# Rebalancing of per-tile work between engines: the power-of-two diagonal, the failure count, the last z chunk, the gamma multiply and the fallback flags

A Trainium2 kernel in raw Bass, reviewed for correctness before it was run.

## The reference

~~~python
import numpy as np
import jax
import jax.numpy as jnp
def _softmax(x, axis=-1):
    return jax.nn.softmax(x, axis=axis)
def _gelu(x):
    return jax.nn.gelu(x, approximate=True)
def _silu(x):
    return jax.nn.silu(x)
def _sigmoid(x):
    return jax.nn.sigmoid(x)
def _layernorm(x, axis=-1, eps=1e-05):
    m = jnp.mean(x, axis=axis, keepdims=True)
    v = jnp.var(x, axis=axis, keepdims=True)
    return (x - m) / jnp.sqrt(v + eps)
def _scatter_add(tgt, idx, src, axis=0):
    return tgt.at[idx].add(src)
def _segment_sum(src, seg, n):
    return jax.ops.segment_sum(src, seg, n)
kernel_name = 'mk_prb_d1_jaxref_r4_74323e'
def setup_inputs(seed: int=0):
    np.random.seed(seed)
    _w = jnp.asarray
    def _L0_attn_setup():
        import math
        import jax, jax.numpy as jnp
        import numpy as np
        EMBED_DIM = 512
        NUM_HEADS = 16
        HEAD_DIM = EMBED_DIM // NUM_HEADS
        CHUNK = 128
        RMS_EPS = 1e-05
        def _build_slopes(n):
            def pow2(n):
                start = 2.0 ** (-2.0 ** (-(math.log2(n) - 3)))
                return [start * start ** i for i in range(n)]
            if math.log2(n).is_integer():
                s = pow2(n)
            else:
                closest = 2 ** math.floor(math.log2(n))
                s = pow2(closest) + pow2(2 * closest)[0::2][:n - closest]
            return jnp.asarray(s, dtype=jnp.float32)
        def _rotary(x_BTHD, offset=0):
            T, D = (x_BTHD.shape[1], x_BTHD.shape[-1])
            freq = (1.0 / 1024.0) ** jnp.linspace(0.0, 1.0, D // 4, dtype=jnp.float32)
            freq = jnp.concatenate([freq, jnp.zeros(D // 4, dtype=jnp.float32)])
            t = jnp.arange(offset, offset + T, dtype=jnp.float32)
            theta = t[:, None] * freq[None, :]
            cos = jnp.cos(theta)[None, :, None, :]
            sin = jnp.sin(theta)[None, :, None, :]
            x1, x2 = jnp.split(x_BTHD.astype(jnp.float32), 2, axis=-1)
            y1 = x1 * cos + x2 * sin
            y2 = -x1 * sin + x2 * cos
            return jnp.concatenate([y1, y2], axis=-1).astype(x_BTHD.dtype)
        def _lightning_attn(q, k, v, slopes):
            B, H, T, D = q.shape
            C = CHUNK
            NC = T // C
            r = jnp.exp(-slopes)
            i = jnp.arange(C, dtype=jnp.float32)
            q_decay = r[:, None] ** (i[None, :] + 1.0)
            k_decay = r[:, None] ** (C - 1.0 - i[None, :])
            diff = i[:, None] - i[None, :]
            mask = diff >= 0
            dmask = jnp.where(mask[None], r[:, None, None] ** jnp.where(mask, diff, 0.0)[None], 0.0)
            r_C = r ** float(C)
            def reshape_chunks(x):
                return x.reshape(B, H, NC, C, D).transpose(2, 0, 1, 3, 4)
            qc, kc, vc = (reshape_chunks(q), reshape_chunks(k), reshape_chunks(v))
            def step(kv, qkv):
                qi, ki, vi = qkv
                inter = jnp.einsum('bhcd,bhde->bhce', qi * q_decay[None, :, :, None], kv)
                scores = jnp.einsum('bhcd,bhsd->bhcs', qi, ki) * dmask[None]
                intra = jnp.einsum('bhcs,bhse->bhce', scores, vi)
                kv_new = r_C[None, :, None, None] * kv + jnp.einsum('bhcd,bhce->bhde', ki * k_decay[None, :, :, None], vi)
                return (kv_new, inter + intra)
            kv0 = jnp.zeros((B, H, D, D), dtype=q.dtype)
            _, out = jax.lax.scan(step, kv0, (qc, kc, vc))
            return out.transpose(1, 2, 0, 3, 4).reshape(B, H, T, D)
        def _rms_norm(x, w):
            var = jnp.mean(jnp.square(x), axis=-1, keepdims=True)
            return x * jax.lax.rsqrt(var + RMS_EPS) * w
        key = jax.random.key(seed)
        ks = jax.random.split(key, 6)
        sc = 1.0 / math.sqrt(EMBED_DIM)
        return {'x': jax.random.normal(ks[0], (4, 1024, EMBED_DIM), dtype=jnp.float32), 'Wq': jax.random.normal(ks[1], (EMBED_DIM, EMBED_DIM), dtype=jnp.float32) * sc, 'Wk': jax.random.normal(ks[2], (EMBED_DIM, EMBED_DIM), dtype=jnp.float32) * sc, 'Wv': jax.random.normal(ks[3], (EMBED_DIM, EMBED_DIM), dtype=jnp.float32) * sc, 'Wo': jax.random.normal(ks[4], (EMBED_DIM, EMBED_DIM), dtype=jnp.float32) * sc, 'rms_w': jnp.ones((EMBED_DIM,), dtype=jnp.float32)}
    _L0_attn_in = _L0_attn_setup()
    def _L0_ffn_setup():
        import jax, jax.numpy as jnp
        import numpy as np
        TARGET_SPARSITY = 0.9
        LN_EPS = 1e-05
        def ternary_quant(W):
            scale = jnp.mean(jnp.abs(W))
            q = jnp.clip(jnp.round(W / (scale + 1e-08)), -1.0, 1.0) * scale
            return W + jax.lax.stop_gradient(q - W)
        def layernorm(x, gamma, beta):
            mu = jnp.mean(x, axis=-1, keepdims=True)
            var = jnp.var(x, axis=-1, keepdims=True)
            return (x - mu) * jax.lax.rsqrt(var + LN_EPS) * gamma + beta
        key = jax.random.key(seed)
        ks = jax.random.split(key, 3)
        B, S, D, N = (4, 512, 512, 2048)
        x = jax.random.normal(ks[0], (B, S, D), dtype=jnp.float32)
        W_syn = jax.random.normal(ks[1], (N, D), dtype=jnp.float32) * (1.0 / np.sqrt(D))
        b_syn = jnp.zeros((N,), dtype=jnp.float32)
        W_out = jax.random.normal(ks[2], (D, N), dtype=jnp.float32) * (1.0 / np.sqrt(N))
        b_out = jnp.zeros((D,), dtype=jnp.float32)
        gamma = jnp.ones((D,), dtype=jnp.float32)
        beta = jnp.zeros((D,), dtype=jnp.float32)
        return {'x': x, 'W_syn': W_syn, 'b_syn': b_syn, 'W_out': W_out, 'b_out': b_out, 'gamma': gamma, 'beta': beta}
    _L0_ffn_in = _L0_ffn_setup()
    _d = {'L0_attn_x': _L0_attn_in['x'], 'L0_attn_Wq': _L0_attn_in['Wq'], 'L0_attn_Wk': _L0_attn_in['Wk'], 'L0_attn_Wv': _L0_attn_in['Wv'], 'L0_attn_Wo': _L0_attn_in['Wo'], 'L0_attn_rms_w': _L0_attn_in['rms_w'], 'L0_ffn_W_syn': _L0_ffn_in['W_syn'], 'L0_ffn_b_syn': _L0_ffn_in['b_syn'], 'L0_ffn_W_out': _L0_ffn_in['W_out'], 'L0_ffn_b_out': _L0_ffn_in['b_out'], 'L0_ffn_gamma': _L0_ffn_in['gamma'], 'L0_ffn_beta': _L0_ffn_in['beta']}
    _x0 = _d['L0_attn_x']
    _d['L0_attn_x'] = jax.random.normal(jax.random.fold_in(jax.random.key(seed), 1), (4, 1024, 512), dtype=_x0.dtype)
    del _x0
    return _d
def reference(L0_attn_x, L0_attn_Wq, L0_attn_Wk, L0_attn_Wv, L0_attn_Wo, L0_attn_rms_w, L0_ffn_W_syn, L0_ffn_b_syn, L0_ffn_W_out, L0_ffn_b_out, L0_ffn_gamma, L0_ffn_beta):
    def _L0_attn_ref(x, Wq, Wk, Wv, Wo, rms_w):
        import math
        import jax, jax.numpy as jnp
        import numpy as np
        EMBED_DIM = 512
        NUM_HEADS = 16
        HEAD_DIM = EMBED_DIM // NUM_HEADS
        CHUNK = 128
        RMS_EPS = 1e-05
        def _build_slopes(n):
            def pow2(n):
                start = 2.0 ** (-2.0 ** (-(math.log2(n) - 3)))
                return [start * start ** i for i in range(n)]
            if math.log2(n).is_integer():
                s = pow2(n)
            else:
                closest = 2 ** math.floor(math.log2(n))
                s = pow2(closest) + pow2(2 * closest)[0::2][:n - closest]
            return jnp.asarray(s, dtype=jnp.float32)
        def _rotary(x_BTHD, offset=0):
            T, D = (x_BTHD.shape[1], x_BTHD.shape[-1])
            freq = (1.0 / 1024.0) ** jnp.linspace(0.0, 1.0, D // 4, dtype=jnp.float32)
            freq = jnp.concatenate([freq, jnp.zeros(D // 4, dtype=jnp.float32)])
            t = jnp.arange(offset, offset + T, dtype=jnp.float32)
            theta = t[:, None] * freq[None, :]
            cos = jnp.cos(theta)[None, :, None, :]
            sin = jnp.sin(theta)[None, :, None, :]
            x1, x2 = jnp.split(x_BTHD.astype(jnp.float32), 2, axis=-1)
            y1 = x1 * cos + x2 * sin
            y2 = -x1 * sin + x2 * cos
            return jnp.concatenate([y1, y2], axis=-1).astype(x_BTHD.dtype)
        def _lightning_attn(q, k, v, slopes):
            B, H, T, D = q.shape
            C = CHUNK
            NC = T // C
            r = jnp.exp(-slopes)
            i = jnp.arange(C, dtype=jnp.float32)
            q_decay = r[:, None] ** (i[None, :] + 1.0)
            k_decay = r[:, None] ** (C - 1.0 - i[None, :])
            diff = i[:, None] - i[None, :]
            mask = diff >= 0
            dmask = jnp.where(mask[None], r[:, None, None] ** jnp.where(mask, diff, 0.0)[None], 0.0)
            r_C = r ** float(C)
            def reshape_chunks(x):
                return x.reshape(B, H, NC, C, D).transpose(2, 0, 1, 3, 4)
            qc, kc, vc = (reshape_chunks(q), reshape_chunks(k), reshape_chunks(v))
            def step(kv, qkv):
                qi, ki, vi = qkv
                inter = jnp.einsum('bhcd,bhde->bhce', qi * q_decay[None, :, :, None], kv)
                scores = jnp.einsum('bhcd,bhsd->bhcs', qi, ki) * dmask[None]
                intra = jnp.einsum('bhcs,bhse->bhce', scores, vi)
                kv_new = r_C[None, :, None, None] * kv + jnp.einsum('bhcd,bhce->bhde', ki * k_decay[None, :, :, None], vi)
                return (kv_new, inter + intra)
            kv0 = jnp.zeros((B, H, D, D), dtype=q.dtype)
            _, out = jax.lax.scan(step, kv0, (qc, kc, vc))
            return out.transpose(1, 2, 0, 3, 4).reshape(B, H, T, D)
        def _rms_norm(x, w):
            var = jnp.mean(jnp.square(x), axis=-1, keepdims=True)
            return x * jax.lax.rsqrt(var + RMS_EPS) * w
        B, T, E = x.shape
        H, D = (NUM_HEADS, HEAD_DIM)
        q = (x @ Wq).reshape(B, T, H, D)
        k = (x @ Wk).reshape(B, T, H, D)
        v = (x @ Wv).reshape(B, T, H, D)
        q = _rotary(q)
        k = _rotary(k)
        q, k, v = (t.transpose(0, 2, 1, 3) for t in (q, k, v))
        slopes = _build_slopes(H)
        attn = _lightning_attn(q, k, v, slopes)
        attn = attn.transpose(0, 2, 1, 3).reshape(B, T, E)
        attn = _rms_norm(attn, rms_w)
        return attn @ Wo
    def _L0_ffn_ref(x, W_syn, b_syn, W_out, b_out, gamma, beta):
        import jax, jax.numpy as jnp
        import numpy as np
        TARGET_SPARSITY = 0.9
        LN_EPS = 1e-05
        def ternary_quant(W):
            scale = jnp.mean(jnp.abs(W))
            q = jnp.clip(jnp.round(W / (scale + 1e-08)), -1.0, 1.0) * scale
            return W + jax.lax.stop_gradient(q - W)
        def layernorm(x, gamma, beta):
            mu = jnp.mean(x, axis=-1, keepdims=True)
            var = jnp.var(x, axis=-1, keepdims=True)
            return (x - mu) * jax.lax.rsqrt(var + LN_EPS) * gamma + beta
        B, S, D = x.shape
        N = W_syn.shape[0]
        x_flat = x.reshape(-1, D)
        z = x_flat @ ternary_quant(W_syn).T + b_syn
        k = max(1, int(N * (1.0 - TARGET_SPARSITY)))
        topv, _ = jax.lax.top_k(z, k)
        thresh = topv[:, -1:]
        hidden = jnp.where(z >= thresh, jax.nn.relu(z), 0.0)
        out = hidden @ ternary_quant(W_out).T + b_out
        out = out.reshape(B, S, D)
        return layernorm(x + out, gamma, beta)
    x = L0_attn_x
    xn = _layernorm(x, axis=-1)
    x = x + _L0_attn_ref(xn, L0_attn_Wq, L0_attn_Wk, L0_attn_Wv, L0_attn_Wo, L0_attn_rms_w) + _L0_ffn_ref(xn, L0_ffn_W_syn, L0_ffn_b_syn, L0_ffn_W_out, L0_ffn_b_out, L0_ffn_gamma, L0_ffn_beta)
    return x
_drawn_inputs = setup_inputs
def setup_inputs(seed=0):
    import zlib
    import numpy as np
    out = dict(_drawn_inputs(seed))
    spreads = {'L0_attn_rms_w': (1.0, 0.2),
     'L0_ffn_b_syn': (0.0, 0.1),
     'L0_ffn_b_out': (0.0, 0.1),
     'L0_ffn_gamma': (1.0, 0.2),
     'L0_ffn_beta': (0.0, 0.1)}
    factors = {}
    for name, (base, spread) in spreads.items():
        noise = np.random.default_rng([zlib.crc32(name.encode()), seed]).standard_normal(out[name].shape)
        drawn = base * np.exp(spread * noise) if base else spread * noise
        out[name] = jnp.asarray(drawn.astype(out[name].dtype))
    for name, factor in factors.items():
        out[name] = (out[name] * factor).astype(out[name].dtype)
    return out
~~~

## The kernel before

This version passed the check below.

Parts that the change does not touch are left out, as marked.

~~~python
from contextlib import ExitStack
import concourse.bass as bass
from concourse import mybir
F32 = mybir.dt.float32
F16 = mybir.dt.float16
BF16 = mybir.dt.bfloat16
I32 = mybir.dt.int32
ALU = mybir.AluOpType
ACT = mybir.ActivationFunctionType
AX = mybir.AxisListType
P = 128
E = 512
H, DH = 16, 32
HG = H // 4
N = 2048
KB = E // P
NB = N // P
TOPK = max(1, int(N * (1.0 - 0.9)))
NT = 32
CHUNKS = 8
RING = 5
XS = 256.0
WS = 2.0 ** 14
AS = 256.0
QS = 32.0
LN_EPS = 1e-5
RANKS = 32
AIM = 19.5
SEGS = 16
SEG = N // SEGS
BIG = 3.0e38
BELOW = 1.0 - 2.0 ** -24
FB = 3 + 2 * (TOPK // 8)
assert TOPK % 8 != 0
def build(nc, x, Wq, Wk, Wv, Wo, rms_w, W_syn, b_syn, W_out, b_out, gamma, beta,
          t_rot, t_dmask, t_qdec, t_kdec, t_rc, t_keep, t_ident, t_iota, out):
    ctx = ExitStack()
    with ctx:
        def sb(name, shape, dt):
            return ctx.enter_context(nc.sbuf_tensor(name, shape, dt))[:]
        def pb(name):
            return ctx.enter_context(nc.psum_tensor(name, [P, 512], F32))[:]
        def sem(name):
            return ctx.enter_context(nc.semaphore(name))
# ... lines 45 to 137 left out
        SCORES = [1, 2, 0, 1]
        flips = {1: [sbank[1], sbank[2], p_av, p_ffn], 3: [sbank[1], sbank[2], p_av, p_ffn]}
        rowsums = {"syn": p_wo[:, 8:12], "out": p_wo[:, 16:20]}
        S = {k: sem(k) for k in (
# ... lines 142 to 177 left out
        def _(sp):
# ... lines 179 to 242 left out
            def step(sp, i, p):
                a, b, u, d = stage(i, p, 2), stage(i, p, 1), stage(i, p, -1), stage(i, p, -2)
                nxt = stage(i, p, 3)
                def high_transposes():
                    wait(sp, "hi_ready", u, 1, 1)
                    wait(sp, "ffn_done", u, 1, 0)
                    sp.dma_start_transpose(hT[:, 0:NB, :], hl[:, 0, :]).then_inc(S["hiT"], 16)
                if u and not (u.n == 0):
                    high_transposes()
# ... lines 252 to 256 left out
                if u:
                    wait(sp, "lo_ready", u, 1, 1)
                    sp.dma_start_transpose(hT[:, NB:2 * NB, :], hl[:, 1, :]).then_inc(S["loT"], 16)
                if d:
                    wait(sp, "out_ready", d, 1, 1)
# ... lines 262 to 276 left out
        def _(act):
# ... lines 278 to 287 left out
            def sign(w, src, dst, thr):
                act.wait_ge(S[f"{w}_thr"], 1)
                nc.scalar.activation(dst, src, ACT.Sign, bias=thr, scale=BELOW).then_inc(S[f"{w}_sign"], 1)
            def qkv_sums(m):
                act.wait_ge(S[f"qkv_loaded{m}"], 16)
# ... lines 293 to 296 left out
            def qkv_high(m):
                act.wait_ge(S["qkv_scale"], m + 1)
                nc.scalar.activation(wqkv[:, 0, :, m * E:(m + 1) * E], qkv_in[:, m], ACT.Copy,
                                     scale=pc[:, 36 + m:37 + m]).then_inc(S[f"qkv_whi{m}"], 1)
            def wo_high():
                act.wait_ge(S["wo_factor"], 1)
                nc.scalar.activation(wo[:, 0], wo_in, ACT.Copy, scale=pc[:, 58:59]).then_inc(S["wo_high"], 1)
            def attention_high(u):
                wait(act, "an_ready", u, 1, 1)
                wait(act, "wo_done", u, 1, 0)
                nc.scalar.activation(ahl[:, 0], aT, ACT.Copy).then_inc(S["ah_ready"], 1)
            def load_syn(q):
                act.dma_start(syn_in[q].rearrange("p (b d) -> p b d", d=E),
                              W_syn.rearrange("(b p) d -> p b d", p=P)[:, 4 * q:4 * q + 4, :]).then_inc(S[f"syn_loaded{q}"], 16)
            def qkv_out(b, m):
# ... lines 312 to 316 left out
                nc.scalar.activation(dst, proj[(b.par + m) % 2], ACT.Copy,
                                     scale=QS / (WS * XS)).then_inc(S["qkv_out"], 1)
            def normalised(a):
                wait(act, "nm_ready", a, 1, 1)
                wait(act, "y_ready", a, 1, -RING + 1)
                if a.n == 3:
                    act.wait_ge(S["outT3"], 16)
                nc.scalar.activation(slot(xn, a), slot(xr, a), ACT.Identity, scale=r256,
                                     bias=nm).then_inc(S["xn_ready"], 1)
                wait(act, "xT_ready", a, 16, 0)
                nc.scalar.activation(xhl[:, 0, :], slot(xr, a), ACT.Identity, scale=r256,
                                     bias=nm).then_inc(S["xh_ready"], 1)
            def qk_high(b):
                for m in range(2):
# ... lines 331 to 333 left out
                    nc.scalar.activation(qks[:, m, :, 0:2 + m:1 + m, :], src.unsqueeze(2).to_broadcast([P, H, 2, DH]),
                                         ACT.Copy).then_inc(S["qk_hi"], 1)
            def syn_flat(q):
                for g in range(4):
                    act.wait_ge(S["syn_flip"], 2 * q - 2 + g + 1)
                    nc.scalar.activation(wsynT[:, 4 * q + g].rearrange("p k t -> p (k t)"), flips[q][g],
                                         ACT.Copy).then_inc(S["syn_flat"], 1)
            def prologue():
                first, second = Tile(0, 0), Tile(0, 1)
# ... lines 343 to 362 left out
                qkv_out(second, 2)
                sign("syn", syn_in[1], syn_t[1], syn_thr[0])
                sign("syn", syn_in[3], syn_other[3], syn_thr[1])
                sign("syn", syn_in[3], syn_t[3], syn_thr[0])
                syn_flat(1)
                qk_high(first)
                syn_flat(3)
                sums("out", (0,))
            def step(act, i, p):
                a, b, t, u, d = (stage(i, p, k) for k in (2, 1, 0, -1, -2))
                tile0 = t and t.n == 0
                def heads_state():
                    wait(act, "state_ready", t, 1, 0)
                    if tile0:
                        act.wait_ge(S["constants"], 6)
                    for j in range(4):
                        head = slice(DH * j, DH * j + DH)
                        nc.scalar.activation(stateD[head, :, head], state[head, :].rearrange("p (g e) -> p g e", g=HG),
                                             ACT.Copy).then_inc(S["stateD_ready"], 1)
                if tile0:
                    heads_state()
                if t:
                    wait(act, "guess_ready", t, 1, 1)
                    wait(act, "z_out", t, 4, 4)
                    wait(act, "av_done", t, 4, 0)
                    nc.scalar.activation(unused, z[:, t.par, :], ACT.Sign, bias=nt0, accum_out=s1).then_inc(S["sum1"], 1)
                if tile0:
                    wo_high()
                if u:
                    wait(act, "h_ready", u, 1, 1)
                    wait(act, "hiT", u, 16, 0)
                    if u.n == 0:
                        act.wait_ge(S["outT2"], 16)
                    nc.scalar.activation(hl[:, 0, :], masked, ACT.Copy).then_inc(S["hi_ready"], 1)
                if b and not (b.n < 3):
                    qkv_out(b, 0)
                if t:
                    if not tile0:
                        heads_state()
                    wait(act, "nt_step", t, 5, 2)
                    nc.scalar.activation(unused, z[:, t.par, :], ACT.Sign, bias=nt1, accum_out=s2).then_inc(S["sum2"], 1)
                if u:
                    attention_high(u)
                if a:
                    normalised(a)
                if t:
                    wait(act, "nt_step", t, 5, 5)
                    nc.scalar.activation(unused, z[:, t.par, :], ACT.Sign, bias=nt2, scale=BELOW,
                                         accum_out=s3).then_inc(S["sum3"], 1)
                if tile0:
                    sums("out", (2, 3, 1))
                elif b:
                    if not (b.n == 2):
                        qkv_out(b, 1)
                    qkv_out(b, 2)
                if t and t.n == 1:
                    act.wait_ge(S["out_loaded0"], 32)
                    act.wait_ge(S["out_tern"], 3)
# ... lines 421 to 424 left out
                if d:
                    wait(act, "yst", d, 4, 4)
                    nc.scalar.activation(y, y, ACT.Identity, scale=rD, bias=mrD).then_inc(S["yn_ready"], 1)
                if t:
                    wait(act, "av_done", t, 4, 4)
                    if t.n == 1:
                        act.wait_ge(S["outT0"], 16)
                    wait(act, "al_ready", t, 1, 0)
                    nc.scalar.activation(aT.rearrange("p g c -> p (g c)"), p_av, ACT.Copy).then_inc(S["aT_ready"], 1)
                    wait(act, "ss_done", t, 1, 0)
                    nc.scalar.activation(sq.rearrange("p g c -> p (g c)"), p_av, ACT.Square).then_inc(S["sq_ready"], 1)
# ... lines 436 to 449 left out
        def _(pool):
            nc.gpsimd.memset(mhalf, -0.5).then_inc(S["constants"], 1)
            nc.gpsimd.memset(half, 0.5).then_inc(S["constants"], 1)
            nc.gpsimd.memset(ones, 1.0).then_inc(S["constants"], 1)
            nc.gpsimd.memset(ones16, 1.0).then_inc(S["constants"], 1)
            nc.gpsimd.memset(state, 0.0).then_inc(S["constants"], 1)
            nc.gpsimd.memset(stateD.rearrange("p g c -> p (g c)"), 0.0).then_inc(S["constants"], 1)
            pool.wait_ge(S["constants"], 6)
            def power(dst, src, name):
                nc.gpsimd.tensor_tensor(dst, src, mhalf, ALU.pow).then_inc(S[name], 1)
            def low_half(a):
                wait(pool, "xn_ready", a, 1, 1)
                wait(pool, "xh_ready", a, 1, 1)
                nc.gpsimd.tensor_tensor(xhl[:, 1, :], slot(xn, a), xhl[:, 0, :], ALU.subtract).then_inc(S["xl_ready"], 1)
            def biases(a):
                wait(pool, "xl_ready", a, 1, 1)
                nc.gpsimd.tensor_tensor(slot(xn, a), slot(xn, a), boutx, ALU.add).then_inc(S["xnb_ready"], 1)
                nc.gpsimd.tensor_tensor(slot(xr, a), slot(xr, a), bet, ALU.add).then_inc(S["beta_added"], 1)
            def rotary(b):
                wait(pool, "qkv_out", b, 3, 2)
# ... lines 470 to 478 left out
                wait(pool, "rot_step", b, 4, 2)
                nc.gpsimd.tensor_tensor(q4[:, :, :, 0:8], q4[:, :, :, 0:8], cos, ALU.mult).then_inc(S["rot_step"], 1)
                wait(pool, "rot_step", b, 4, 3)
                nc.gpsimd.tensor_tensor(q4[:, :, :, 0:8], q4[:, :, :, 0:8], r4, ALU.add).then_inc(S["rot_step"], 1)
            def qk_low(b):
                for m in range(2):
                    wait(pool, "qk_hi", b, 2, m + 1)
                    nc.gpsimd.tensor_tensor(qks[:, m, :, 2 - m, :],
                                            qk[:, b.par, m * E:(m + 1) * E].rearrange("p (h d) -> p h d", h=H),
                                            qks[:, m, :, 0, :], ALU.subtract).then_inc(S["qk_lo"], 1)
            def prologue():
# ... lines 490 to 494 left out
                pool.wait_ge(S["qkv_wlo"], 3)
                nc.gpsimd.memset(qks[:, :, :, 3, :], 0.0).then_inc(S["stack_zero"], 1)
                pool.wait_ge(S["rot_loaded"], 16)
                rotary(first)
# ... lines 499 to 502 left out
                pool.wait_ge(S["spread"], 1)
                nc.gpsimd.tensor_tensor(pc[:, 55:56], pc[:, 52:53], half, ALU.pow).then_inc(S["spread_root"], 1)
            def step(pool, i, p):
                a, b, t, u, d = (stage(i, p, k) for k in (2, 1, 0, -1, -2))
                if u:
                    wait(pool, "veR_ready", u, 1, 1)
                    nc.gpsimd.tensor_tensor(rstdR, veR, mhalf, ALU.pow).then_inc(S["rstdR_ready"], 1)
                if t:
                    wait(pool, "qkv_out", t, 3, 3)
                    wait(pool, "kv_done", t, 1, 0)
                    if t.n == 0:
                        pool.wait_ge(S["tables_loaded"], 5 * 16)
                    nc.gpsimd.tensor_tensor(vd.rearrange("p (h e) -> p h e", h=H),
                                            v[:, t.par, :].rearrange("p (h e) -> p h e", h=H),
                                            kdec.unsqueeze(2).to_broadcast([P, H, DH]), ALU.mult).then_inc(S["vd_ready"], 1)
                if t:
                    wait(pool, "state_ready", t, 1, 0)
                    ch = t.n % CHUNKS
                    k = rc[:, ch, :]
                    nc.gpsimd.tensor_tensor(kvs.rearrange("p (g e) -> p g e", g=HG), state.rearrange("p (g e) -> p g e", g=HG),
                                            k.unsqueeze(2).to_broadcast([P, HG, DH]), ALU.mult).then_inc(S["kvs_ready"], 1)
                if a:
                    wait(pool, "ln_stat", a, 3, 3)
                    power(r256, ve, "r256_ready")
                if u and not (u.n >= NT - 2):
                    wait(pool, "hi_ready", u, 1, 1)
                    wait(pool, "loT", u, 16, 0)
                    if u.n == 0:
                        pool.wait_ge(S["outT1"], 16)
                    nc.gpsimd.tensor_tensor(hl[:, 1, :], masked, hl[:, 0, :], ALU.subtract).then_inc(S["lo_ready"], 1)
                if u:
                    wait(pool, "ah_ready", u, 1, 1)
                    nc.gpsimd.tensor_tensor(ahl[:, 1], aT, ahl[:, 0], ALU.subtract).then_inc(S["al_ready"], 1)
                if a:
                    low_half(a)
                if d:
                    wait(pool, "yst", d, 4, 3)
                    nc.gpsimd.tensor_tensor(rD, veD, mhalf, ALU.pow).then_inc(S["rD_ready"], 1)
                if a:
                    biases(a)
                if b:
                    rotary(b)
                if d:
                    wait(pool, "yn_ready", d, 1, 1)
                    nc.gpsimd.tensor_tensor(y, y, gam, ALU.mult).then_inc(S["yg_ready"], 1)
                if t:
                    wait(pool, "sq_ready", t, 1, 1)
                    nc.gpsimd.tensor_tensor(sq[:, 0:2, :], sq[:, 0:2, :], sq[:, 2:4, :], ALU.add).then_inc(S["sq_sum"], 1)
                    wait(pool, "sq_sum", t, 2, 1)
                    nc.gpsimd.tensor_tensor(sq[:, 0, :], sq[:, 0, :], sq[:, 1, :], ALU.add).then_inc(S["sq_sum"], 1)
                if d:
                    wait(pool, "yg_ready", d, 1, 1)
                    wait(pool, "att_added", d, 1, 1)
                    wait(pool, "out_stored", d, 16, 0)
                    nc.gpsimd.tensor_tensor(o, y, slot(xr, d), ALU.add).then_inc(S["out_ready"], 1)
                if b:
                    qk_low(b)
            prologue()
            run_steps(pool, step)
        @block.tensor
        def _(pe):
            after = {(1, 0): ("qkv_out", 2), (1, 1): ("qkv_out", 3), (0, 3): ("qkv_out", 6), (0, 4): ("qkv_out", 5),
                     (1, 3): ("z_out", 4), (1, 4): ("z_out", 3)}
            def row_flipped(k):
                if k < 3:
                    pe.wait_ge(S["qkv_abs"], k + 1)
                else:
                    pe.wait_ge(*(S["bsyn_max"], 1) if k == 3 else (S["wo_abs"], 1))
                c0 = 24 + k if k < 3 else (40, 57)[k - 3]
                at = k % 4 * P
                nc.tensor.transpose(p_ffn[0:1, at:at + P], pc[:, c0:c0 + 1], ident).then_inc(S["row_ready"], 1)
            def row_spread(k):
                pe.wait_ge(S["row_top"], k + 1)
# ... lines 576 to 582 left out
            def syn_flipped(q):
                for g in range(4):
# ... lines 585 to 592 left out
                    last.then_inc(S["syn_flip"], 1)
            def projection(b, n, between=None):
                wait(pe, "xT_ready", b, 16, 16)
                if b.n < 2 and (b.n, n) in after:
                    pe.wait_ge(S[after[b.n, n][0]], after[b.n, n][1])
                elif n < 2:
# ... lines 599 to 608 left out
                else:
                    pairs = [(k, wsynT[:, 4 * (n - 3):4 * (n - 2), k % KB, :]) for k in range(2 * KB)]
                if b.n == 0 and n < 3:
                    pe.wait_ge(S[f"qkv_whi{n}"], 1)
                elif b.n == 0:
# ... lines 614 to 662 left out
            def step(pe, i, p):
# ... lines 664 to 683 left out
                        h = 4 * g + j
                        last = nc.tensor.matmul(p_av[32 * j:32 * j + 32, g * P:(g + 1) * P],
                                                v[:, t.par, h * DH:(h + 1) * DH], Pr[:, g % 2, j, :],
                                                start=False, stop=g == HG - 1, skip_group_check=True)
                    last.then_inc(S["av_done"], 1)
                def failures():
                    wait(pe, "fail_ready", u, 1, 1)
                    if u.n == 0:
                        pe.wait_ge(S["out_thr"], 1)
                    wait(pe, "att_added", u, 1, 0)
                    nc.tensor.matmul(p_wo[0:1, 0:1], fail, ones[:, 0:1], start=True, stop=True).then_inc(S["fail_all"], 1)
                def factors_spread():
                    wait(pe, "diag_ready", u, 1, 1)
                    nc.tensor.matmul(p_wo[:, P:2 * P], ones16, diag, start=True, stop=True).then_inc(S["factors_spread"], 1)
                def network(d, between=None):
                    wait(pe, "hiT", d, 16, 16)
                    wait(pe, "y_ready", d, 1, 0)
                    if d.n == 0:
                        for q in range(4):
                            pe.wait_ge(S[f"outT{q}"], 16)
                    for k in range(2 * NB):
                        if k == NB - 2 and between:
                            between()
                        if k == NB:
                            wait(pe, "loT", d, 16, 16)
                        last = nc.tensor.matmul(p_ffn, hT[:, k, :], woutT[:, k % NB, :], start=k == 0,
                                                stop=k == 2 * NB - 1)
                    last.then_inc(S["ffn_done"], 1)
                if d and not (d.n >= NT - 2):
                    network(d, failures)
                elif u:
                    failures()
                if t and t.n > 1:
                    q_transposed(t)
                if b and b.n > 1:
                    for n in range(3):
                        projection(b, n)
                        if n == 0:
                            factors_spread()
                elif u:
                    factors_spread()
                if t and t.n == 1:
                    q_transposed(t)
                if t:
# ... lines 728 to 736 left out
                    scores(2)
                if u and u.n == NT - 1:
                    network(u)
                if u:
# ... lines 741 to 744 left out
                    for m, (l, w, g) in enumerate(terms):
                        if l and g == 0:
                            wait(pe, "al_ready", u, 1, 1)
                        last = nc.tensor.matmul(p_wo, ahl[:, l, g, :], wo[:, w, g, :], start=m == 0, stop=m == len(terms) - 1)
# ... lines 749 to 784 left out
        def _(dve):
# ... lines 786 to 799 left out
            def row_topped(k):
                dve.wait_ge(S["row_ready"], k + 1)
                at = k % 4 * P
                nc.vector.tensor_reduce(tops[0:1, k:k + 1], p_ffn[0:1, at:at + P], AX.X,
                                        ALU.max).then_inc(S["row_top"], 1)
            def qkv_factor(m):
                dve.wait_ge(S["row_all"], m + 1)
# ... lines 807 to 809 left out
                then(nc.vector.reciprocal(scale, pow_))
                nc.vector.tensor_scalar(scale, scale, WS, None, ALU.mult).then_inc(S["qkv_scale"], 1)
            def qkv_weights():
                row_topped(0)
# ... lines 814 to 852 left out
            def biases():
# ... lines 854 to 857 left out
                then(nc.vector.tensor_scalar(pc[:, 42:43], pc[:, 42:43], -1.0, None, ALU.mult))
                nc.vector.tensor_tensor(pc[:, 40:41], pc[:, 40:41], pc[:, 42:43], ALU.max).then_inc(S["bsyn_max"], 1)
            def mean_abs(w, c1, scale, thr):
                dve.wait_ge(S[f"{w}_sum"], 1)
                then(nc.vector.reduce_sum(pc[:, c1:c1 + 1], rowsums[w], AX.X))
# ... lines 863 to 887 left out
            def row_shift(a):
                wait(dve, "r256_ready", a, 1, 1)
                nc.vector.tensor_scalar(nm, mv[:, 0:1], r256, -1.0, ALU.mult, ALU.mult).then_inc(S["nm_ready"], 1)
            def z_chunk(b, n):
                wait(dve, "z_done", b, 4, n + 1)
                if n == 0:
# ... lines 894 to 901 left out
            def prologue():
# ... lines 903 to 908 left out
                dve.wait_ge(S["ident_loaded"], 16)
                nc.vector.tensor_copy(ident16, ident).then_inc(S["ident16_ready"], 1)
                qkv_weights()
                syn_weights()
                dve.wait_ge(S["tables_loaded"], 5 * 16)
                q_decayed(first)
                for n in range(4):
                    z_chunk(first, n)
                    wait(dve, "z_out", first, 4, n + 1)
                    then(nc.vector.bn_stats(seed6[:, n, :], z[:, 0, n * 512:(n + 1) * 512]))
# ... lines 919 to 922 left out
                then(nc.vector.bn_aggr(pc[:, 50:52], seed6))
                nc.vector.tensor_scalar(pc[:, 52:53], pc[:, 51:52], 1e-30, None, ALU.max).then_inc(S["spread"], 1)
                dve.wait_ge(S["spread_root"], 1)
                then(nc.vector.tensor_scalar(ndh, pc[:, 55:56], -0.5 / 359.4, None, ALU.mult))
# ... lines 927 to 932 left out
                dve.wait_ge(S["wo_high"], 1)
                dve.wait_ge(S["wo_factor"], 1)
                nc.vector.scalar_tensor_tensor(wo[:, 1], wo_in, pc[:, 58:59], wo[:, 0], ALU.mult,
                                               ALU.subtract).then_inc(S["wo_low"], 1)
            def step(dve, i, p):
                a, b, t, u, d = (stage(i, p, k) for k in (2, 1, 0, -1, -2))
                def probs(g):
                    wait(dve, "scores_done", t, 4, g + 1)
                    wait(dve, "av_done", t, 4, g - 1)
                    wait(dve, "sum3", t, 1, 1)
                    nc.vector.scalar_tensor_tensor(Pr[:, g % 2].rearrange("p j c -> p (j c)"), sbank[SCORES[g]], ppp,
                                                   dmask[:, 4 * g:4 * g + 4, :].rearrange("p j c -> p (j c)"),
                                                   ALU.mult, ALU.mult).then_inc(S["P_ready"], 1)
                def attention_added(u):
                    wait(dve, "wo_done", u, 1, 1)
                    wait(dve, "beta_added", u, 1, 1)
                    wait(dve, "factor_step", u, 3, 3)
                    nc.vector.scalar_tensor_tensor(slot(xr, u), p_wo, att_factor, slot(xr, u), ALU.mult,
                                                   ALU.add).then_inc(S["att_added"], 1)
                def factors(u):
                    wait(dve, "rstdR_ready", u, 1, 1)
                    nc.vector.tensor_scalar(step_up.bitcast(I32), rstdR.bitcast(I32), 0x7F800000, None,
                                            ALU.bitwise_and).then_inc(S["factor_step"], 1)
                    nc.vector.tensor_scalar(mant.bitcast(I32), rstdR.bitcast(I32), 0x007FFFFF, 0x3F800000, ALU.bitwise_and,
                                            ALU.bitwise_or).then_inc(S["factor_step"], 1)
                    wait(dve, "factor_step", u, 3, 1)
                    nc.vector.tensor_scalar(diag, ident, step_up, None, ALU.mult).then_inc(S["diag_ready"], 1)
                    wait(dve, "factor_step", u, 3, 2)
                    nc.vector.tensor_scalar(att_factor, mant, wo_back, None, ALU.mult).then_inc(S["factor_step"], 1)
                def attention_normalised(u):
                    wait(dve, "factors_spread", u, 1, 1)
                    wait(dve, "aT_ready", u, 1, 1)
                    spread = p_wo[:, P:2 * P].unsqueeze(1).to_broadcast([P, HG, P])
                    nc.vector.scalar_tensor_tensor(aT, spread, AS, aT, ALU.mult, ALU.mult).then_inc(S["an_ready"], 1)
                def segments(k):
                    wait(dve, "w_out", t, 1, 1)
                    wait(dve, "top_step", t, 12, 0)
                    for n in range(4 * k, 4 * k + 4):
                        nc.vector.max(cand[:, 0, 8 * n:8 * n + 8], masked[:, n * SEG:(n + 1) * SEG]).then_inc(S["seg_done"], 1)
                if u:
                    wait(dve, "fail_all", u, 1, 1)
                    nc.vector.tensor_copy(failint[0:1, 0:1], p_wo[0:1, 0:1]).then_inc(S["fail_count"], 1)
                if t and t.n > 1:
                    z_chunk(t, 3)
                if u:
                    wait(dve, "kv_done", u, 1, 1)
                    wait(dve, "kvs_ready", u, 1, 1)
                    ch = u.n % CHUNKS
                    kp = keep[:, ch:ch + 1]
                    nc.vector.scalar_tensor_tensor(state, sbank[2][:, 0:P], kp, kvs, ALU.mult, ALU.add).then_inc(S["state_ready"], 1)
                    wait(dve, "ss_done", u, 1, 1)
                    nc.vector.tensor_scalar(veR, sbank[0][:, 0:1], 1.0 / E, LN_EPS, ALU.mult, ALU.add).then_inc(S["veR_ready"], 1)
                    wait(dve, "fail_count", u, 1, 1)
                    missed = dve.value_load(failint[0:1, 0:1])
                    with dve.If(missed > 0):
                        wait(dve, "seg_done", u, 16, 16)
                        nc.vector.tensor_copy(masked, z[:, u.par, :]).then_inc(S["general"], 1)
                        with dve.Fori(0, TOPK // 8) as r:
                            dve.wait_ge(S["general"], u.n * FB + r * 2 + 1)
                            apart(dve)
                            nc.vector.max(fb8, masked).then_inc(S["general"], 1)
                            dve.wait_ge(S["general"], u.n * FB + r * 2 + 2)
                            apart(dve)
                            nc.vector.match_replace(masked, fb8, masked, -BIG).then_inc(S["general"], 1)
                        dve.wait_ge(S["general"], u.n * FB + FB - 2)
                        apart(dve)
                        nc.vector.max(fb8, masked).then_inc(S["general"], 1)
                        dve.wait_ge(S["general"], u.n * FB + FB - 1)
                        nc.vector.tensor_copy(val, fb8[:, TOPK % 8 - 1:TOPK % 8]).then_inc(S["general"], 1)
                    with dve.Else():
                        dve.sem_inc(S["general"], FB)
                    dve.wait_ge(S["general"], u.n * FB + FB)
                    nc.vector.tensor_scalar(thr, val, 0.0, None, ALU.max).then_inc(S["thr_ready"], 1)
                    nc.vector.tensor_scalar(vq, val, -0.25, None, ALU.mult).then_inc(S["guess_step"], 1)
                    wait(dve, "guess_step", u, 1, 1)
                    nc.vector.scalar_tensor_tensor(nt0, nt0, 0.75, vq, ALU.mult, ALU.add).then_inc(S["guess_ready"], 1)
# ... lines 1009 to 1012 left out
                    nc.vector.scalar_tensor_tensor(masked, z[:, u.par, :], thr, z[:, u.par, :], ALU.is_ge,
                                                   ALU.mult).then_inc(S["h_ready"], 1)
                if t and t.n > 0:
                    q_decayed(t)
                if a:
                    row_stats(a)
                if t:
                    wait(dve, "guess_ready", t, 1, 1)
                    nc.vector.tensor_scalar(pre, nt0, off, None, ALU.subtract).then_inc(S["nt_step"], 1)
                    wait(dve, "sum1", t, 1, 1)
                    wait(dve, "nt_step", t, 5, 1)
                    nc.vector.tensor_scalar(nt1, s1, ndh, pre, ALU.mult, ALU.add).then_inc(S["nt_step"], 1)
                if a:
                    row_shift(a)
                if t and t.n == 0:
                    wo_low()
                if u:
# ... lines 1030 to 1049 left out
                if t:
                    wait(dve, "nt_step", t, 5, 2)
                    nc.vector.tensor_scalar(pre, nt1, off, None, ALU.subtract).then_inc(S["nt_step"], 1)
                    wait(dve, "sum2", t, 1, 1)
                    wait(dve, "nt_step", t, 5, 3)
                    nc.vector.tensor_scalar(nt2, s2, ndh, pre, ALU.mult, ALU.add).then_inc(S["nt_step"], 1)
                    wait(dve, "nt_step", t, 5, 4)
                    nc.vector.tensor_scalar(t2, nt2, -1.0, None, ALU.mult).then_inc(S["nt_step"], 1)
                def below():
                    wait(dve, "nt_step", t, 5, 5)
                    wait(dve, "lo_ready", t, 1, 0)
                    nc.vector.scalar_tensor_tensor(masked, z[:, t.par, :], t2, z[:, t.par, :], ALU.is_le,
                                                   ALU.mult).then_inc(S["w_out"], 1)
                tile0 = t and t.n == 0
                if t:
                    below()
# ... lines 1066 to 1076 left out
                if b:
                    z_chunk(b, 0)
                if t:
                    probs(2)
                    probs(3)
                    segments(1)
                if b:
                    z_chunk(b, 1)
                if u and not (u.n == NT - 1):
                    attention_added(u)
                if d and d.n == NT - 1:
                    attention_added(d)
                if t:
                    segments(2)
                if b:
                    z_chunk(b, 2)
                if t:
                    segments(3)
                if tile0:
                    z_chunk(b, 3)
                if t:
                    wait(dve, "sum3", t, 1, 1)
                    nc.vector.tensor_scalar(rank, s3, -0.5, TOPK - N / 2, ALU.mult, ALU.add).then_inc(S["top_step"], 1)
                    wait(dve, "seg_done", t, 16, 16)
                    nc.vector.tensor_reduce(m8, cand[:, 0, :].rearrange("p (s k) -> p s k", k=8)[:, :, 7], AX.X,
                                            ALU.max).then_inc(S["top_step"], 1)
                    for r in range(RANKS // 8):
                        nc.vector.max(top[:, 8 * r:8 * r + 8], cand[:, r % 2, :]).then_inc(S["top_step"], 1)
                        if r < RANKS // 8 - 1:
                            wait(dve, "top_step", t, 12, 3 + 2 * r)
                            nc.vector.match_replace(cand[:, (r + 1) % 2, :], top[:, 8 * r:8 * r + 8], cand[:, r % 2, :],
                                                    -BIG).then_inc(S["top_step"], 1)
                            wait(dve, "top_step", t, 12, 4 + 2 * r)
                    wait(dve, "top_step", t, 12, 9)
                    nc.vector.scalar_tensor_tensor(sel, iota, rank, top, ALU.is_equal, ALU.mult,
                                                   accum_out=val).then_inc(S["top_step"], 1)
                    wait(dve, "top_step", t, 12, 10)
                    nc.vector.tensor_scalar(pre, val, 0.0, None, ALU.is_le).then_inc(S["top_step"], 1)
                    nc.vector.tensor_tensor(s1, m8, val, ALU.is_gt).then_inc(S["top_step"], 1)
                    wait(dve, "top_step", t, 12, 12)
                    nc.vector.tensor_tensor(fail, pre, s1, ALU.max).then_inc(S["fail_ready"], 1)
                if tile0:
                    mean_abs("out", 18, scale_out, out_thr)
                    then(nc.vector.scalar_tensor_tensor(so, scale_out, 0.5 * XS / 16384.0, pc[:, 43:44], ALU.mult,
                                                        ALU.mult))
                    wait(dve, "av_done", t, 4, 4)
                    ternary("out", out_in[3], out_t[3], unused, out_thr)
                    ternary_of_signs("out", out_t[2], signs_b, 2)
            prologue()
            run_steps(dve, step)
_INS = ["L0_attn_x", "L0_attn_Wq", "L0_attn_Wk", "L0_attn_Wv", "L0_attn_Wo", "L0_attn_rms_w", "L0_ffn_W_syn",
        "L0_ffn_b_syn", "L0_ffn_W_out", "L0_ffn_b_out", "L0_ffn_gamma", "L0_ffn_beta"]
def tables():
    import numpy as np
    f = np.float32
    freq = (f(1.0 / 1024.0) ** np.linspace(0.0, 1.0, DH // 4, dtype=f)).astype(f)
    theta = (np.arange(CHUNKS * P, dtype=f)[:, None] * freq[None, :]).astype(f).astype(np.float64)
    cos, sin = np.cos(theta), np.sin(theta)
    rot = np.stack([cos, sin, -sin], 1).reshape(CHUNKS, P, 3, 8).transpose(1, 0, 2, 3)
    start = 2.0 ** (-2.0 ** (-(np.log2(H) - 3)))
    slopes = np.array([start * start ** i for i in range(H)]).astype(f)
    r = np.exp(-slopes.astype(np.float64)).astype(f).astype(np.float64)
# ... lines 1139 to 1144 left out
    keep = np.tile((np.arange(CHUNKS) < CHUNKS - 1).astype(f), (P, 1))
    rc = keep[:, :, None] * np.repeat(rg.T ** 128.0, DH, axis=0)[:, None, :]
    iota = np.tile(np.arange(1, RANKS + 1, dtype=f), (P, 1))
# ... lines 1148 to 1150 left out
def kernel(**inputs):
# ... lines 1152 to 1157 left out
    for name in _INS:
# ... lines 1159 to 1164 left out
        args.append(nc.dram_tensor(f"in_{name}_dram", a.shape, _mybir.dt.from_np(a.dtype), kind="ExternalInput").ap())
    for name, a in tables().items():
        arrays[f"{name}_dram"] = a
        args.append(nc.dram_tensor(f"{name}_dram", a.shape, _mybir.dt.from_np(a.dtype), kind="ExternalInput").ap())
    args.append(nc.dram_tensor("out_0_dram", (NT * P, E), F32, kind="ExternalOutput").ap())
# ... lines 1170 to 1173 left out
~~~

## The change

The change takes load off the Vector engine and shortens waits in the steady-state step. The diagonal of power-of-two row factors is now made on the Scalar engine at the head of its step. The failure-count matmul moves to the boundary between the high and low halves of the feed-forward product. The Vector engine evacuates the last z chunk before it waits for that count, and GpSimd sums the squares before it applies gamma. Two `[P, 1]` `tensor_tensor` operations become `tensor_scalar` operations with a per-partition operand.

~~~diff
--- before.py
+++ after.py
@@ -380,8 +380,12 @@
                         nc.scalar.activation(stateD[head, :, head], state[head, :].rearrange("p (g e) -> p g e", g=HG),
                                              ACT.Copy).then_inc(S["stateD_ready"], 1)
                 if tile0:
                     heads_state()
+                if u:
+                    wait(act, "factor_step", u, 3, 1)
+                    wait(act, "factors_spread", u, 1, 0)
+                    nc.scalar.activation(diag, ident, ACT.Copy, scale=step_up).then_inc(S["diag_ready"], 1)
                 if t:
                     wait(act, "guess_ready", t, 1, 1)
                     wait(act, "z_out", t, 4, 4)
                     wait(act, "av_done", t, 4, 0)
@@ -541,16 +545,16 @@
                 if a:
                     biases(a)
                 if b:
                     rotary(b)
-                if d:
-                    wait(pool, "yn_ready", d, 1, 1)
-                    nc.gpsimd.tensor_tensor(y, y, gam, ALU.mult).then_inc(S["yg_ready"], 1)
                 if t:
                     wait(pool, "sq_ready", t, 1, 1)
                     nc.gpsimd.tensor_tensor(sq[:, 0:2, :], sq[:, 0:2, :], sq[:, 2:4, :], ALU.add).then_inc(S["sq_sum"], 1)
                     wait(pool, "sq_sum", t, 2, 1)
                     nc.gpsimd.tensor_tensor(sq[:, 0, :], sq[:, 0, :], sq[:, 1, :], ALU.add).then_inc(S["sq_sum"], 1)
+                if d:
+                    wait(pool, "yn_ready", d, 1, 1)
+                    nc.gpsimd.tensor_tensor(y, y, gam, ALU.mult).then_inc(S["yg_ready"], 1)
                 if d:
                     wait(pool, "yg_ready", d, 1, 1)
                     wait(pool, "att_added", d, 1, 1)
                     wait(pool, "out_stored", d, 16, 0)
@@ -701,9 +705,9 @@
                     if d.n == 0:
                         for q in range(4):
                             pe.wait_ge(S[f"outT{q}"], 16)
                     for k in range(2 * NB):
-                        if k == NB - 2 and between:
+                        if k == NB and between:
                             between()
                         if k == NB:
                             wait(pe, "loT", d, 16, 16)
                         last = nc.tensor.matmul(p_ffn, hT[:, k, :], woutT[:, k % NB, :], start=k == 0,
@@ -950,14 +954,13 @@
                     nc.vector.scalar_tensor_tensor(slot(xr, u), p_wo, att_factor, slot(xr, u), ALU.mult,
                                                    ALU.add).then_inc(S["att_added"], 1)
                 def factors(u):
                     wait(dve, "rstdR_ready", u, 1, 1)
+                    wait(dve, "diag_ready", u, 1, 0)
                     nc.vector.tensor_scalar(step_up.bitcast(I32), rstdR.bitcast(I32), 0x7F800000, None,
                                             ALU.bitwise_and).then_inc(S["factor_step"], 1)
                     nc.vector.tensor_scalar(mant.bitcast(I32), rstdR.bitcast(I32), 0x007FFFFF, 0x3F800000, ALU.bitwise_and,
                                             ALU.bitwise_or).then_inc(S["factor_step"], 1)
-                    wait(dve, "factor_step", u, 3, 1)
-                    nc.vector.tensor_scalar(diag, ident, step_up, None, ALU.mult).then_inc(S["diag_ready"], 1)
                     wait(dve, "factor_step", u, 3, 2)
                     nc.vector.tensor_scalar(att_factor, mant, wo_back, None, ALU.mult).then_inc(S["factor_step"], 1)
                 def attention_normalised(u):
                     wait(dve, "factors_spread", u, 1, 1)
@@ -968,13 +971,13 @@
                     wait(dve, "w_out", t, 1, 1)
                     wait(dve, "top_step", t, 12, 0)
                     for n in range(4 * k, 4 * k + 4):
                         nc.vector.max(cand[:, 0, 8 * n:8 * n + 8], masked[:, n * SEG:(n + 1) * SEG]).then_inc(S["seg_done"], 1)
+                if t and t.n > 1:
+                    z_chunk(t, 3)
                 if u:
                     wait(dve, "fail_all", u, 1, 1)
                     nc.vector.tensor_copy(failint[0:1, 0:1], p_wo[0:1, 0:1]).then_inc(S["fail_count"], 1)
-                if t and t.n > 1:
-                    z_chunk(t, 3)
                 if u:
                     wait(dve, "kv_done", u, 1, 1)
                     wait(dve, "kvs_ready", u, 1, 1)
                     ch = u.n % CHUNKS
@@ -1111,11 +1114,11 @@
                     nc.vector.scalar_tensor_tensor(sel, iota, rank, top, ALU.is_equal, ALU.mult,
                                                    accum_out=val).then_inc(S["top_step"], 1)
                     wait(dve, "top_step", t, 12, 10)
                     nc.vector.tensor_scalar(pre, val, 0.0, None, ALU.is_le).then_inc(S["top_step"], 1)
-                    nc.vector.tensor_tensor(s1, m8, val, ALU.is_gt).then_inc(S["top_step"], 1)
+                    nc.vector.tensor_scalar(s1, m8, val, None, ALU.is_gt).then_inc(S["top_step"], 1)
                     wait(dve, "top_step", t, 12, 12)
-                    nc.vector.tensor_tensor(fail, pre, s1, ALU.max).then_inc(S["fail_ready"], 1)
+                    nc.vector.tensor_scalar(fail, pre, s1, None, ALU.max).then_inc(S["fail_ready"], 1)
                 if tile0:
                     mean_abs("out", 18, scale_out, out_thr)
                     then(nc.vector.scalar_tensor_tensor(so, scale_out, 0.5 * XS / 16384.0, pc[:, 43:44], ALU.mult,
                                                         ALU.mult))
~~~

## The check

The check is the build for the chip, then a run in the instruction-level simulator with its race detector on. The run must end, and the outputs must be finite and agree with the reference within bounds. The ways it can end:

A. it passes
B. a data race: two accesses to the same memory (SBUF, PSUM or DRAM) that nothing orders, a PSUM bank conflict among them
C. a semaphore race: a wait that different increments can meet, or an increment or clear that is not ordered with a wait and can change what the wait sees
D. deadlock or hang: instructions wait on each other for ever, whether the build finds the cycle, the simulator stops, or the run times out
E. NaN or inf turns up in an output or on the way
F. wrong values: finite, but they differ from the reference by more than the check allows
G. a read of memory that was never written or still holds another tile's data, or an access out of bounds
H. the build refuses the kernel: no space, an operand or instruction that the hardware rules do not allow, or a check of the builder such as low-precision accumulation
I. the chip stops the program with an error

## The review, before the run

**`diag`, new cross-engine chain (highest risk).**
- The writer is now ScalarE and the reader is PE in `factors_spread`.
- RAW on `step_up`: `wait(act, "factor_step", u, 3, 1)` asks for 3n+1. The `step_up` operation makes exactly that increment, and only DVE increments this semaphore, in program order.
- WAR on `diag`: `wait(act, "factors_spread", u, 1, 0)` asks for n, so the previous tile's matmul has read it.
- WAR on `step_up`: DVE gains `wait(dve, "diag_ready", u, 1, 0)`, so ScalarE has finished reading tile n-1.
- Counts: `factor_step` still gets 3 per tile and `diag_ready` still gets 1, now from ScalarE alone. Tile 0 waits for 0 on both back edges.
- The dropped DVE wait at `factor_step` 1 protected only the old `diag` read. The wait at 2 still covers `mant`, and with it both reads of `rstdR`.
- `ident` reaches ScalarE through DVE, which waited for `ident_loaded` in its prologue.

**PSUM bank `p_wo`.** `factors_spread` writes the bank from which DVE copies `failint`. DVE waits for `fail_count` before `value_load`, and `factors(u)` needs `rstdR_ready`, which follows `veR`. The chain from copy to `factor_step`, ScalarE, `diag_ready` and PE is therefore still closed, with no collision.

**Deadlock from the ScalarE position (least trusted).**
- The new wait stands in front of `sum1`. DVE must reach `factors(u)` without first needing this step's `sum1`. The call itself is in an omitted part.
- If it sits in lines 1009 to 1012, between `guess_ready` and `h_ready`, there is no cycle. ScalarE already waited at this point for `guess_ready`, which lies behind `fail_all`, `kv_done` and `ss_done`.
- The only additions are then GpSimd's `rstdR`, first in its step, and one short DVE operation, `step_up`.
- If it sits at line 1030 or later, DVE waits for `sum1` while ScalarE waits for `factor_step`, and the kernel hangs at the first step with u.
- The early slot fits better. `factors` is split from `attention_normalised`, PE spreads the factors right after the first projection, and GpSimd makes `rstdR` first. A diagonal ahead of `sum1` makes sense only if `step_up` is early.

**Failure count at `k == NB`.** `failures` waits for `fail_ready` of u, set at the end of DVE's previous step, and for the previous `att_added`. Two more high-half matmuls now run first and add no wait. The `loT` wait that follows belongs to d, whose low half was produced in the previous step. The output is in `p_wo`, so the open group in `p_ffn` keeps its bits.

**`z_chunk(t, 3)` before the `fail_all` wait.** Its `z_done` value 4n+4 appears to come from the previous PE step, when t was b; the projection call is in an omitted part. PE does not need `fail_count` to get there. The chunk writes z and the failure copy writes `failint`, so neither touches the other's data.

**GpSimd order.** `sq_ready` of t comes after `yn_ready` of d in ScalarE's program, so the moved gamma multiply only starts later. Nothing on the path to `sq_ready` needs `yg_ready`. The final add still waits for `yg_ready`, `att_added` and `out_stored`.

**Flags.** `tensor_scalar(s1, m8, val, None, ALU.is_gt)` keeps the operand order m8 > val. `val` is complete by the wait for `top_step` 10, `m8` is the second increment, and `fail` waits for 12. There are still 12 increments per tile. Pointer scalars with a `None` second scalar are already used here, for example with `off`.

**Legality and numerics.** `ACT.Copy` with a `[P, 1]` scale already stands in `qkv_high`. The factor is a power of two times 1 or 0, so the product is exact on ScalarE. The Trainium skill's ScalarE page puts Copy in every table set, so no wrong table can be hit. Shapes match the old instruction, and no memory is read unwritten.

**Last tiles.** For u = NT-1 without t, the diagonal still runs and the counts stay equal.

Chances: A 80%, B 4%, C 2%, D 9%, E 1%, F 1%, G 1%, H 2%, I 0%.

Forecast: A.

## The result

The version deadlocked.

~~~text
DeadlockException: Deadlock detected!
simulate(): machine quiescent with 18 timeline(s) still parked — deadlock:
  core 0 I-10997: parked on SemWait { wait: SyncWait { sync_type: semaphore, id: 148, ant_name: Some("out_sign"), wait_mode: sem_ge_imm, wait_value: Some(4), wait_reg: None }, receive_overhead_ns: 7 }
  core 0 I-10999: parked on DeviceAcquire { device: Engine { engine: DVE, component: WAIT_STAGE }, role: OTHER, parts: DeviceParts { mask: 65535, mode: 0 } }
  core 0 I-11001: parked on DeviceAcquire { device: Engine { engine: DVE, component: WAIT_STAGE }, role: OTHER, parts: DeviceParts { mask: 65535, mode: 0 } }
  core 0 I-11003: parked on DeviceAcquire { device: Engine { engine: DVE, component: WAIT_STAGE }, role: OTHER, parts: DeviceParts { mask: 65535, mode: 0 } }
  core 0 I-11005: parked on DeviceAcquire { device: Engine { engine: DVE, component: WAIT_STAGE }, role: OTHER, parts: DeviceParts { mask: 65535, mode: 0 } }
  core 0 I-11007: parked on DeviceAcquire { device: Engine { engine: DVE, component: WAIT_STAGE }, role: OTHER, parts: DeviceParts { mask: 65535, mode: 0 } }
  core 0 I-11009: parked on DeviceAcquire { device: Engine { engine: DVE, component: WAIT_STAGE }, role: OTHER, parts: DeviceParts { mask: 65535, mode: 0 } }
  core 0 I-11011: parked on DeviceAcquire { device: Engine { engine: DVE, component: WAIT_STAGE }, role: OTHER, parts: DeviceParts { mask: 65535, mode: 0 } }
  core 0 I-112: parked on SemWait { wait: SyncWait { sync_type: semaphore, id: 149, ant_name: Some("out_tern"), wait_mode: sem_ge_imm, wait_value: Some(3), wait_reg: None }, receive_overhead_ns: 0 }
  core 0 I-2376: parked on SemWait { wait: SyncWait { sync_type: semaphore, id: 159, ant_name: Some("ln_stat"), wait_mode: sem_ge_imm, wait_value: Some(12), wait_reg: None }, receive_overhead_ns: 35 }
  core 0 I-2378: parked on DeviceAcquire { device: Engine { engine: Pool, component: WAIT_STAGE }, role: OTHER, parts: DeviceParts { mask: 65535, mode: 0 } }
  core 0 I-4136: parked on DeviceAcquire { device: Engine { engine: PE, component: WAIT_STAGE }, role: OTHER, parts: DeviceParts { mask: 65535, mode: 0 } }
  core 0 I-4136: parked on SemWait { wait: SyncWait { sync_type: semaphore, id: 186, ant_name: Some("diag_ready"), wait_mode: sem_ge_imm, wait_value: Some(1), wait_reg: None }, receive_overhead_ns: 29 }
  core 0 I-4138: parked on DeviceAcquire { device: Engine { engine: PE, component: WAIT_STAGE }, role: OTHER, parts: DeviceParts { mask: 65535, mode: 0 } }
[cut]
~~~

## The repair

A later version passed the same check. Against the failing version:

~~~diff
--- before.py
+++ after.py
@@ -716,19 +716,19 @@
                 if d and not (d.n >= NT - 2):
                     network(d, failures)
                 elif u:
                     failures()
                 if t and t.n > 1:
                     q_transposed(t)
                 if b and b.n > 1:
                     for n in range(3):
                         projection(b, n)
-                        if n == 0:
+                        if n == (2 if b.n == 2 else 0):
                             factors_spread()
                 elif u:
                     factors_spread()
                 if t and t.n == 1:
                     q_transposed(t)
                 if t:
                     wait(pe, "qTd_ready", t, 1, 1)
                     wait(pe, "stateD_ready", t, 4, 4)
                     wait(pe, "sq_ready", t, 1, 0)
~~~

## Why

**Where things stand in code order.**
- PE's step for b.n = 2 runs `projection(b, n)` for n = 0, 1, 2. `factors_spread()` stands after n = 0, so its `wait(pe, "diag_ready", u, 1, 1)` is ahead of projections 1 and 2 of tile 2.
- The change moved the producer of `diag_ready` from DVE's `factors(u)` to ScalarE. On ScalarE it stands near the head of the step, behind everything in the previous step.
- ScalarE's step has special cases for tile 2. `if b and not (b.n < 3): qkv_out(b, 0)` and `if not (b.n == 2): qkv_out(b, 1)` leave out its copies m = 0 and m = 1. Those copies must therefore stand elsewhere in ScalarE's program.

**The trip.** `diag_ready` 1 means u.n = 0, so PE is in the step with t.n = 1, b.n = 2, a.n = 3. Pool's `ln_stat` 12 is 3·3 + 3, which is a.n = 3, the same step.

**The cycle.** PE waits for ScalarE's first diagonal. ScalarE, before reaching it, waits for a projection of tile 2 that PE has placed after `factors_spread()`. The fit is a `qkv_out` of tile 2 at the end of ScalarE's step for t.n = 0 (in lines 436 to 449, left out). m = 1 needs projection 1.

**Why ScalarE must wait on PE directly.**
- DVE is parked on `out_sign` 4, and the shown `sign` helper that increments such semaphores runs on ScalarE.
- Pool waits for DVE's `ln_stat`.
- The `out_tern` 3 waiter waits for DVE's ternaries. It is probably SP, because ScalarE's own `out_tern` wait comes after the new diagonal.
- All three thus hang on ScalarE. If ScalarE hung on any of them, a cycle without PE would exist, and a repair that touches only PE could not remove it.

**Why the version before passed.** The diagonal was made on DVE, which does not run these copies. Pool had passed `veR_ready` of u.n = 0, so DVE was already past `veR`. Suppose DVE's `out_sign` 4 wait stood ahead of `factors(u)`. The increment comes behind ScalarE's stuck place, so the old version would have closed the same loop through DVE. It follows that `factors(u)` comes first, that `factor_step` had probably been met, and that ScalarE's new wait on it is not the blocker.

**The repair.** `if n == (2 if b.n == 2 else 0):` puts `factors_spread()` after all three projections for tile 2 only. ScalarE's early copies then get their data, ScalarE reaches the diagonal, and PE's wait is met. This reverses the order that closed the loop. It is a cure: no wait was dropped or weakened, and the later version passed. Tiles from 3 on keep the old place, because ScalarE's copies for them come after the diagonal in the same step.

**Not involved.** At t.n = 1 there is no d, so neither the gamma multiply nor `between` at `k == NB` had run, and the early `z_chunk(t, 3)` needs t.n > 1. The `tensor_scalar` flags change no wait. All four are still there in the passing version.

**Not settled.** No parked line of ScalarE is among those shown, and the copies m = 0 and m = 1 of tile 2 are in left-out lines. Whether placing the matmul after n = 1 would be enough was not run.

## On a chip

This would hang a chip as well: PE runs its matmuls and ScalarE its instructions in program order, and each waits on a semaphore that only the other can advance. This rests on the code and on the Trainium skill's "Debugging Trainium Hangs" page, which names an unsatisfiable set of semaphore waits as a cause of hangs.

## The review in hindsight

The review looked for a deadlock at the right instruction but from one end only. It asked whether DVE could reach `factors(u)` without ScalarE's `sum1` and concluded: "If it sits in lines 1009 to 1012, between `guess_ready` and `h_ready`, there is no cycle." That covers what the new instruction waits for. It leaves out what stands behind PE's wait for the result and what ScalarE must finish first.

The review even used the decisive fact as comfort: "PE spreads the factors right after the first projection". It did not go on to note that projections 1 and 2 then stand behind `diag_ready`, nor ask whether ScalarE needs either of them before the diagonal.

The ScalarE lines that hold tile 2's early copies are left out, and the review cannot be blamed for those. But the printed exceptions `if b and not (b.n < 3): qkv_out(b, 0)` and `if not (b.n == 2): qkv_out(b, 1)` showed that tile 2's copies m = 0 and m = 1 do not stand in their usual place. Asking where they had gone, and setting that against PE's loop for `b.n > 1`, would have raised the suspicion before any run.

Its treatment of the read and write hazards on `diag` and `step_up`, of the failure count, the z chunk and the flags stands. The passing version keeps all of those lines.

## What to carry to other kernels

When a producer moves to another engine, check both ends: what it now waits for, and what already stands ahead of it in the new engine's program. For each consumer, list the work queued behind its wait and ask whether the new engine needs any of it, directly or through another engine, before it reaches the producer. Do this separately for the first tiles, where conditions such as `b.n == 2` mean that the order differs from the steady state.
